# A change to a kernel

A Trainium2 kernel in raw Bass. Each change is traced through the code before it is run; then its result is given, and at the end why.

## The inputs

From the reference program:

~~~python
kernel_name = 'mk_perceiver_d1_seqx_r4_71f5f1'
~~~

The reference program's inputs, by name, type and shape:

~~~text
x: float32 [8, 64, 1024]
ctx_4096: float32 [8, 1024, 1024]
L0_xattn_W_lin1: float32 [128, 512]
L0_xattn_b_lin1: float32 [128]
L0_xattn_W_lin2: float32 [128, 512]
L0_xattn_b_lin2: float32 [128]
L0_xattn_W_conv1: float32 [64, 128]
L0_xattn_W_conv2: float32 [128, 128]
L0_xattn_W_conv3: float32 [64, 256]
L0_attn_scales_q: float32 [8, 4096]
L0_attn_scales_k: float32 [8, 1024]
L0_attn_scales_v: float32 [8, 1024]
L0_attn_scales_o: float32 [32, 1024]
L0_attn_qw_q: int32 [1024, 4096]
L0_attn_qw_k: int32 [1024, 1024]
L0_attn_qw_v: int32 [1024, 1024]
L0_attn_qw_o: int32 [4096, 1024]
L0_ffn_W: float32 [1024, 1024]
L0_ffn_b: float32 [1024]
L0_ffn_A: float32 [1024, 32]
L0_ffn_Bmat: float32 [32, 1024]
L0_ffn_LiMEs: float32 [8, 32]
~~~

## The kernel

This version passes the check below. Parts that the changes do not touch are left out, as marked.

~~~python
from contextlib import ExitStack
import numpy as np
import concourse.bass as bass
from concourse import mybir
ALU = mybir.AluOpType
ACT = mybir.ActivationFunctionType
AX = mybir.AxisListType
F32, F16, BF16, I32 = mybir.dt.float32, mybir.dt.float16, mybir.dt.bfloat16, mybir.dt.int32
NP_BF16 = mybir.dt.np(BF16)
P = 128
B, C, N = 8, 64, 1024
M = 4
KNN = 10
NB = N // P
EPS = 1e-5
WSCALE = 256.0
class Kernel:
    def __init__(self, nc, given):
        self.nc, self.given = nc, given
# ... lines 20 to 27 left out
    def __init__(self, eng, sem, start=0):
        self.eng, self.sem, self.start, self.n = eng, sem, start, 0
# ... lines 30 to 38 left out
    def sb(name, shape, dt=F32):
        return ctx.enter_context(nc.sbuf_tensor(name + tag, shape, dt))
    def ps(name, shape, dt=F32):
        return ctx.enter_context(nc.psum_tensor(name + tag, shape, dt))
    def sem(name):
        k.sems.append(nc.alloc_semaphore(name + tag))
        return k.sems[-1]
    return sb, ps, sem
def curve_keys(k):
    nc = k.nc
    with ExitStack() as ctx:
        sb, ps, sem = placing(k, ctx)
# ... lines 51 to 63 left out
        T = sb("T", [P, 3, M, 64], I32)
        mask = sb("mask", [P, 2, 64], I32)
# ... lines 66 to 84 left out
        with nc.Block() as block:
# ... lines 86 to 117 left out
            def _(v):
# ... lines 119 to 168 left out
                for bit in range(9, 0, -1):
                    low = (1 << bit) - 1
# ... lines 171 to 215 left out
def curve_ranks(k):
    nc = k.nc
    R = B * M
    RING = 4
    with ExitStack() as ctx:
        sb, ps, sem = placing(k, ctx)
# ... lines 222 to 226 left out
        psT = ps("psT", [P, 2, NB, R], F32)
# ... lines 228 to 234 left out
        with nc.Block() as block:
            @block.sync
            def _(sp):
                sp.dma_start(rows[:, :, :], k.d_key.rearrange("h b m n -> (b m) h n")).then_inc(s_rows, 16)
                keyw = k.d_key.rearrange("h b m n -> (b m) h n")
                def load(r, i):
                    sp.dma_start(wide[:, i, :, :], bass.AP(
                        tensor=keyw.tensor, offset=keyw[bass.ds(r, 1), 0:1, 0:1].offset,
                                 ap=[[0, P], [R * N, 2], [1, N]])).then_inc(s_wide[i], 16)
# ... lines 244 to 293 left out
def split_features(k, src, centre, wd, O):
    nc = k.nc
    with ExitStack() as ctx:
        sb, ps, sem = placing(k, ctx)
        hi = sb("hi", [C, 2, N], F16)
# ... lines 299 to 301 left out
        psC = [ps(f"psC{i}", [P, NB * O]) for i in range(2)]
# ... lines 303 to 308 left out
        s_c = sem("s_c")
# ... lines 310 to 313 left out
        with nc.Block() as block:
# ... lines 315 to 329 left out
            def _(v):
                def rest(b):
                    v.wait_ge(s_chi, b + 1)
                    v.tensor_tensor(part(b, 1), psC[b % 2][:, :].rearrange("p (n o) -> p n o", o=O), part(b, 0),
                                    ALU.subtract).then_inc(s_clo, 1)
# ... lines 335 to 385 left out
        sb, ps, sem = placing(k, ctx)
# ... lines 387 to 437 left out
        sb, ps, sem = placing(k, ctx)
        s_w, s_comb, s_hi = sem("s_w"), sem("s_comb"), sem("s_hi")
        lin, win, conv, bias, psN, psD = [], [], [], [], [], []
        for i, (_, _, _, _, O, _, _, _) in enumerate(layers):
# ... lines 442 to 483 left out
GP = 11
ROWS = GP * KNN
STEP = 64
# ... lines 487 to 493 left out
def edge_layer(k, centre, wn, O, maxh, mv):
    nc = k.nc
    with ExitStack() as ctx:
        sb, ps, sem = placing(k, ctx)
# ... lines 498 to 503 left out
        spread = sb("spread", [P, 2, STEP * KNN], F16)
# ... lines 505 to 514 left out
        psS = [ps(f"psS{i}", [P, 512]) for i in range(2)]
# ... lines 516 to 522 left out
        s_S = sem("s_S")
        s_sth = sem("s_sth")
        s_dve = sem("s_dve")
        s_sub = sem("s_sub")
        s_exp = sem("s_exp")
# ... lines 528 to 539 left out
        with nc.Block() as block:
            @block.sync
            def _(sp):
# ... lines 543 to 545 left out
                def load(b, u):
                    for hl in range(2):
                        for c in range(2):
                            at = 4 * hl + 2 * c
                            sp.dma_start(Gs[:, u, hl, c, PAD:PAD + N],
                                         k.d_g[bass.ds(b, 1), at:at + 2].rearrange("o h m c n -> (o h m c) n")
                                         ).then_inc(s_load[u], 16)
                    flat = k.d_f.rearrange("b c n -> (b c) n")
                    for c in range(2):
                        for h in range(2):
                            at = flat[bass.ds(b * C + (32 * c + 16 * h), 16), :]
                            sp.dma_start(fr[64 * h:64 * h + 64, u, c, 0:N],
                                         bass.AP(tensor=at.tensor, offset=at.offset, ap=[[0, M], [N, 16], [1, N]])
                                         ).then_inc(s_load[u], 16)
# ... lines 560 to 611 left out
            def _(pe):
# ... lines 613 to 619 left out
                def scores(n, u, first):
                    pe.wait_ge(s_pool, staged(n))
                    pe.wait_ge(s_sth, 2 * (n + 1))
                    if not first:
                        pe.wait_ge(s_sub, n - 1)
                    at = (n // 2) % (PER // 2) * NS + u * NS
                    pe.matmul(psS[u][0:ROWS, 0:NS], mkl[:, :], mk[:, bass.ds(at, NS)], start=True, stop=False)
                    for g in range(G):
                        for c in range(2):
                            for hl in range(2):
                                last = pe.matmul(psS[u][0:ROWS, 80 * g + 40 * c:80 * g + 40 * c + 40],
                                                 d16[:, u, c, GP * g:GP * g + GP, :],
                                                 sth[:, u, hl, c, GP * g:GP * g + WIN, :],
                                                 start=False, stop=(g == G - 1 and c == 1 and hl == 1))
                    last.then_inc(s_S, 1)
                def turn(n, u, first):
                    pe.wait_ge(s_A, n + 1)
                    if not first:
                        pe.wait_ge(s_AT, n)
                    for g in range(G):
                        last = pe.transpose(psA[:, g // 3, ROWS * (g % 3):ROWS * (g % 3) + ROWS],
                                            A[:, u, g // 2, P * (g % 2):P * (g % 2) + P], k.id32[0:ROWS, 0:ROWS])
                    last.then_inc(s_T, 1)
# ... lines 643 to 691 left out
            def _(act):
# ... lines 693 to 702 left out
                def turned(n, u):
                    act.wait_ge(s_T, n + 1)
                    act.wait_ge(s_Y, n + 1)
                    act.copy(AT[:, u, :].rearrange("p (j n) -> p j n", j=2), psA[:, :, 0:3 * ROWS]).then_inc(s_AT, 1)
                def exps(n, u):
                    act.wait_ge(s_sub, n + 1)
                    act.activation(E[:, u, :, :], E[:, u, :, :], ACT.Exp, scale=0.125).then_inc(s_exp, 1)
# ... lines 710 to 736 left out
            def _(v):
# ... lines 738 to 741 left out
                def soften(n, u):
                    v.wait_ge(s_S, n + 3)
                    S = psS[u][0:ROWS, 0:G * 4 * WIN].rearrange("p (g n h) -> p g h n", n=WIN, h=2)
                    e = E[:, u, :, :, :].rearrange("p g n h -> p g h n")
                    m = top[:, u, :].rearrange("p (g h) -> p g h", h=2)
                    v.tensor_reduce(m, S, AX.X, ALU.max).then_inc(s_dve, 1)
                    v.wait_ge(s_dve, n * EV + 2)
                    v.tensor_tensor(e, S, m.unsqueeze(3).to_broadcast([ROWS, G * 2, 2, WIN]),
                                    ALU.subtract).then_inc(s_sub, 1)
# ... lines 751 to 790 left out
def instance_norm(k, x, mv, hb, O):
    nc = k.nc
    with ExitStack() as ctx:
        sb, ps, sem = placing(k, ctx)
# ... lines 795 to 802 left out
        with nc.Block() as block:
# ... lines 804 to 808 left out
            def _(v):
                ch = Counted(v, s_chain)
                v.tensor_scalar(var[0:O, :], mv[0:O, :, 1], EPS, None, ALU.add).then_inc(s_var, 1)
# ... lines 812 to 839 left out
    for _ in range(3):
# ... lines 841 to 844 left out
def window_masks():
    pick = np.kron(np.eye(GP, dtype=np.float32), np.ones((1, KNN), np.float32))
# ... lines 847 to 862 left out
def points_out(k):
    nc = k.nc
    with ExitStack() as ctx:
        sb, ps, sem = placing(k, ctx)
# ... lines 867 to 877 left out
        with nc.Block() as block:
            @block.sync
            def _(sp):
                sp.dma_start(w3[:, :, :], k.given["w_conv3"].rearrange("(h p) o -> p h o", p=P)).then_inc(s_w3, 16)
                sp.dma_start(xin[:, :, :], k.given["x"].rearrange("b c n -> c b n")).then_inc(s_xin, 16)
# ... lines 883 to 895 left out
            def _(act):
                for b in range(B):
                    act.wait_ge(s_h, b + 1)
                    act.copy(x3[:, b, :].rearrange("c (h n) -> c h n", h=2), psH[b % 2][0:C, :, :]).then_inc(s_ev, 1)
# ... lines 900 to 911 left out
        with nc.Block() as block:
            @block.vector
            def _(v):
                for b in range(B):
                    v.tensor_tensor(x3[:, b, :], x3[:, b, :], xin[:, b, :], ALU.add).then_inc(s_add, 1)
# ... lines 917 to 922 left out
TOK = B * C
TB = TOK // P
KC = N // P
def token_norm(k, X, xh, xl, load):
    nc = k.nc
    with ExitStack() as ctx:
        sb, ps, sem = placing(k, ctx)
# ... lines 930 to 946 left out
        with nc.Block() as block:
# ... lines 948 to 952 left out
            def _(v):
# ... lines 954 to 963 left out
                v.tensor_scalar(var[:, :], mv[:, :, 1], EPS, None, ALU.add).then_inc(s_var, 1)
# ... lines 965 to 974 left out
            def _(act):
                act.wait_ge(s_var, 1)
                act.activation(std[:, :], var[:, :], ACT.Sqrt).then_inc(s_std, 1)
                for c in range(KC):
                    act.wait_ge(s_T, c + 1)
                    act.copy(xh[:, c, :], psX[c % 4][:, :, :].rearrange("p t n -> p (t n)")).then_inc(s_hi, 1)
            @block.tensor
            def _(pe):
                pe.wait_ge(s_xn, TB)
                for c in range(KC):
# ... lines 985 to 989 left out
NH, NKV, HD = 32, 8, 128
REP = NH // NKV
def split_scales(v, ch, dst, src, done):
    for p in range(3):
        for _ in range(p):
            ch.then(v.tensor_copy(dst[p], src[p]))
            ch.then(v.tensor_tensor(src[p], src[p], dst[p], ALU.subtract))
        last = v.tensor_copy(dst[p], src[p])
# ... lines 998 to 1000 left out
def attention(k, xh, xl, ctxh, ctxl):
    nc = k.nc
    with ExitStack() as ctx:
        sb, ps, sem = placing(k, ctx)
# ... lines 1005 to 1012 stand in the diff
            raw = sb1("raw", [96, NH * HD // 4])
            s_pick = sem1("s_pick")
            s_raw = sem1("s_raw")
            s_zero = sem1("s_zero")
            s_sc = sem1("s_sc")
            s_chain = sem1("s_chain")
# ... lines 1019 to 1025 stand in the diff
                            sp.wait_ge(s_sc, i)
                        for p in range(3):
                            sp.dma_start(raw[32 * p:32 * p + KC, :], src).then_inc(s_raw, 16)
                    sp.wait_ge(s_pick, 16)
# ... lines 1030 to 1033 left out
                def _(v):
                    v.wait_ge(s_zero, 1)
                    ch = Counted(v, s_chain)
                    for i in range(6):
                        v.wait_ge(s_raw, 16 * 3 * (i + 1))
                        g = 2 if i < 4 else NKV
                        src = [raw[32 * p:32 * p + KC, :].rearrange("r (g n) -> r g n", g=g) for p in range(3)]
                        if i < 4:
                            dst = [sc[32 * p:32 * p + KC, 2 * i:2 * i + 2, 0:QC] for p in range(3)]
                        else:
                            o = QC + HD * (i - 4)
                            dst = [sc[32 * p:32 * p + KC, :, o:o + HD] for p in range(3)]
                        split_scales(v, ch, dst, src, s_sc)
        wt = sb("wt", [P, 2, QC])
        wh = sb("wh", [P, 2, KC, QC + KV], F16)
        wl = sb("wl", [P, 2, KC, QC + KV], F16)
        cos = sb("cos", [P, C])
# ... lines 1051 to 1060 stand in the diff
        top = sb("top", [P, 2, B])
        tot = sb("tot", [P, 2, B])
        inv = sb("inv", [P, 2, B])
        PT = sb("PT", [P, 2, TB, P])
        psB = [ps(f"psB{i}", [P, 512]) for i in range(2)]
        psP = [ps(f"psP{i}", [P, 512]) for i in range(2)]
        psS = ps("psS", [P, B, C])
        psT = ps("psT", [P, TB, P])
        psC = ps("psC", [P, 2, TB, 2, C])
        s_c = sem("s_c")
        s_wq = [sem("s_wq0"), sem("s_wq1")]
        s_bc = sem("s_bc")
        s_deq = sem("s_deq")
# ... lines 1074 to 1077 left out
        s_qk = sem("s_qk")
        s_vT = sem("s_vT")
        s_tr = sem("s_tr")
        s_V = sem("s_V")
        s_S = sem("s_S")
        s_soft = sem("s_soft")
        s_sub = sem("s_sub")
        s_exp = sem("s_exp")
        s_prob = sem("s_prob")
        s_PT = sem("s_PT")
        s_ctx = sem("s_ctx")
# ... lines 1089 to 1115 stand in the diff
                def spread(g, j, first=False):
# ... lines 1117 to 1125 stand in the diff
                        pe.wait_ge(s_vT, g + 1)
                    elif not (first and slot < 2):
                        pe.wait_ge(s_rope, g * ROT + {0: -1, 1: 0, 2: 1, 4: 2, 5: 3}[slot])
                    o = {0: QC, 1: QC + HD}.get(slot, (slot - 2) * HD)
                    for c in range(KC):
# ... lines 1131 to 1136 stand in the diff
                    if not first:
                        pe.wait_ge(s_PT, 2 * g)
# ... lines 1139 to 1145 stand in the diff
                        pe.wait_ge(s_qk, (g + 1) * ROT)
                    if not (first and h == 0):
                        pe.wait_ge(s_sub, 2 * g + h)
# ... lines 1149 to 1155 stand in the diff
                    pe.wait_ge(s_prob, 2 * g + (h + 1))
                    if h == 0:
                        pe.wait_ge(s_V, g + 1)
                    else:
                        pe.wait_ge(s_PT, 2 * g + 1)
# ... lines 1161 to 1217 stand in the diff
                    H = HD // 2
                    v.tensor_tensor(rc[:, n % 2, :, :], x, cb, ALU.mult)
                    v.tensor_tensor(rs[0:H, n % 2, :, :], x[H:P], tb[H:P], ALU.mult)
                    v.tensor_tensor(rs[H:P, n % 2, :, :], x[0:H], tb[0:H], ALU.mult).then_inc(s_rope, 1)
# ... lines 1222 to 1236 stand in the diff
                    v.wait_ge(s_ch, 2 * g + (h + 1))
                    for r in range(2):
                        hi, lo = (c[:, bass.ds(g * REP + 2 * h, 2), :]
                                  .rearrange("p x (t r s) -> p r x t s", r=2, s=C)[:, r] for c in (ctxh, ctxl))
# ... lines 1241 to 1310 stand in the diff
                    c, o, w = block_of(j)
# ... lines 1312 to 1340 stand in the diff
    with ExitStack() as ctx:
        sb, ps, sem = placing(k, ctx)
# ... lines 1343 to 1348 stand in the diff
        wh = sb("wh", [P, 4, W], F16)
        wl = sb("wl", [P, 4, W], F16)
        psB = [ps(f"psB{i}", [P, 512]) for i in range(2)]
        psO = [ps(f"psO{i}", [P, 512]) for i in range(TB)]
# ... lines 1353 to 1356 left out
        s_bc = sem("s_bc")
        s_deq = sem("s_deq")
        s_hi = sem("s_hi")
        s_lo = sem("s_lo")
# ... lines 1361 to 1366 stand in the diff
        def blocks(eng, each, begin=None, end=None):
            with eng.Fori(0, 2) as hf:
                if begin:
                    begin(hf)
                with eng.Fori(0, 2) as q:
                    for i in range(2 * OCT):
                        each(hf, q, i, hf * HALF + q * (2 * OCT) + i)
                if end:
                    end(hf)
        with nc.Block() as block:
            @block.sync
# ... lines 1378 to 1383 stand in the diff
                    if o >= 2:
                        sp.wait_ge(s_deq, OCT * (o - 1))
                    sp.dma_start(ow[:, o % 2, :, :], wo[:, o % 4 * OCT:o % 4 * OCT + OCT, o // 4 * W:o // 4 * W + W]
# ... lines 1387 to 1393 stand in the diff
                    pe.matmul(psB[i % 2][:, :], pickf[:, bass.ds(h * P, P)], sc[:, bass.ds(col, W)],
                              start=True, stop=True).then_inc(s_bc, 1)
                def clear(start):
# ... lines 1397 to 1402 left out
                def each(hf, q, i, J):
                    pe.wait_ge(s_deq, J + 1)
                    spread(i, (J + 2) % HALF, (J + 2) // HALF * W)
                    pe.wait_ge(s_lo, J + (AHEAD + 1))
                    h = q * (2 * OCT) + i
                    for b in range(TB):
                        hi, lo = (c[:, bass.ds(h * TOK + P * b, P)] for c in cf)
                        for x, w in ((hi, wh), (lo, wh), (hi, wl)):
# ... lines 1411 to 1416 stand in the diff
                blocks(pe, each, begin, lambda hf: clear(False).then_inc(s_half, 1))
            @block.vector
            def _(v):
# ... lines 1420 to 1423 left out
                split_scales(v, ch, [sc[32 * p:32 * p + NH, 0:N] for p in range(3)],
                             [raw[32 * p:32 * p + NH, :] for p in range(3)], s_sc)
                def each(hf, q, i, J):
# ... lines 1427 to 1430 left out
                    v.scalar_tensor_tensor(wt[:, i % AHEAD, :], ow[:, i // OCT, i % OCT, :], 8.0, psB[i % 2][:, :],
                                           ALU.subtract, ALU.mult).then_inc(s_deq, 1)
                def end(hf):
                    v.wait_ge(s_half, hf + 1)
                    for b in range(TB):
                        x = X[:, b, bass.ds(hf * W, W)]
                        v.scalar_tensor_tensor(x, psO[b][:, :], 1 / WSCALE, x, ALU.mult, ALU.add).then_inc(s_x, 1)
# ... lines 1438 to 1440 left out
            def _(act):
                def each(hf, q, i, J):
                    act.wait_ge(s_deq, J + 1)
                    act.wait_ge(s_mm, J + 1)
                    act.copy(wh[:, i % AHEAD, :], wt[:, i % AHEAD, :]).then_inc(s_hi, 1)
# ... lines 1446 to 1457 left out
def feed_forward(k, X, xh, xl):
    nc = k.nc
    with ExitStack() as ctx:
        sb, ps, sem = placing(k, ctx)
# ... lines 1462 to 1485 left out
        s_c = sem("s_c")
# ... lines 1487 to 1508 left out
        with nc.Block() as block:
            @block.sync
            def _(sp):
                sp.dma_start(bias[:, :], k.given["ffn_b"].partition_broadcast(P)).then_inc(s_c, 16)
                sp.dma_start(bm[:, :], k.given["ffn_Bmat"]).then_inc(s_c, 16)
                sp.dma_start(lim[:, :], k.given["ffn_lim"]).then_inc(s_c, 16)
                sp.dma_start(limT[:, :], k.given["ffn_limT"]).then_inc(s_c, 16)
                sp.dma_start(odd[:, :], k.given["c_odd"]).then_inc(s_c, 16)
                for c in range(KC):
                    if c >= 2:
                        sp.wait_ge(s_lo, c - 1)
                    sp.dma_start(w[:, c % 2, 0:N], k.given["ffn_WT"][c * P:(c + 1) * P, :]).then_inc(s_w[c % 2], 16)
                    sp.dma_start(w[:, c % 2, N:WA], k.given["ffn_A"][c * P:(c + 1) * P, :]).then_inc(s_w[c % 2], 16)
# ... lines 1522 to 1527 left out
            def _(act):
# ... lines 1529 to 1534 left out
                act.activation(e[:, :, :], e[:, :, :], ACT.Exp).then_inc(s_act, 1)
                act.wait_ge(s_need, 2)
                act.activation(g[:, :, :], g[:, :, :], ACT.Sigmoid, scale=2.0).then_inc(s_act, 1)
            @block.gpsimd
            def _(pool):
                pool.wait_ge(s_mx, 1)
                pool.partition_all_reduce(mxa[:, :], mx[:, :], P, bass.bass_isa.ReduceOp.max).then_inc(s_all, 1)
            @block.tensor
            def _(pe):
                trio = ((xh, wh), (xl, wh), (xh, wl))
                pe.wait_ge(s_lo, KC)
# ... lines 1546 to 1550 left out
                for i, (b, h) in enumerate(tiles):
# ... lines 1552 to 1559 left out
                    if i == 0:
                        pe.wait_ge(s_zT, 1)
                        pe.wait_ge(s_c, 16 * 5)
# ... lines 1563 to 1579 left out
            def _(v):
# ... lines 1581 to 1585 left out
                v.wait_ge(s_c, 16 * 5)
                def hidden(i):
                    b, h = tiles[i]
                    v.wait_ge(s_h, i + 1)
                    v.scalar_tensor_tensor(H[:, b, 512 * h:512 * h + 512], psH[i % 4][:, :], 1 / WSCALE,
                                           bias[:, 512 * h:512 * h + 512], ALU.mult, ALU.add).then_inc(s_H, 1)
# ... lines 1592 to 1640 left out
                for i, (b, h) in enumerate(tiles):
                    v.wait_ge(s_dl, i + 1)
                    x = X[:, b, 512 * h:512 * h + 512]
                    v.tensor_tensor(x, x, psH[i % 4][:, :], ALU.add).then_inc(s_y, 1)
def constants(k):
    with k.nc.semaphore("s_const") as s_const, k.nc.Block() as block:
        @block.sync
        def _(sp):
            pairs = ((k.id32, k.given["c_id32"]), (k.id16, k.given["c_id16"]), (k.ramp, k.given["c_ramp"]))
            for dst, src in pairs:
                sp.dma_start(dst[:, :], src).then_inc(s_const, 16)
# ... lines 1652 to 1658 left out
def build(nc, given):
    k = Kernel(nc, given)
    with ExitStack() as ctx:
        sb, ps, sem = placing(k, ctx)
        k.id32 = sb("id32", [P, P])
        k.id16 = sb("id16", [P, P], F16)
        with ExitStack() as first:
# ... lines 1666 to 1671 left out
            outputs = (C, 2 * C)
# ... lines 1673 to 1676 left out
            combine_weights(k, [(given[f"lin{i + 1}"], given[f"win{i + 1}"], given[f"w_conv{i + 1}"],
                                 given[f"b_lin{i + 1}"], O, wn[i], wd[i], hb[i]) for i, O in enumerate(outputs)])
            curve_keys(k)
            curve_ranks(k)
            for i, (O, src) in enumerate(zip(outputs, (k.F, k.M2))):
                with ExitStack() as layer:
                    sb, ps, sem = placing(k, layer)
                    centre = sb("centre", [P, B * NB, 2, O], F16)
                    with ExitStack() as turned:
                        sb, ps, sem = placing(k, turned)
                        k.fT = sb("fT", [P, B, NB, P], F16)
                        split_features(k, src, centre, wd[i], O)
# ... lines 1689 to 1696 left out
        with ExitStack() as second:
            sb, ps, sem = placing(k, second)
            xh = sb("xh", [P, KC, TOK], F16)
            xl = sb("xl", [P, KC, TOK], F16)
# ... lines 1701 to 1707 stand in the diff
            X = sb("X", [P, TB, N])
            out_projection(k, X, ctxh, ctxl)
            token_norm(k, X, xh, xl, False)
            feed_forward(k, X, xh, xl)
def rope_tables():
    inv = 1.0 / np.float32(10000.0) ** (np.arange(0, HD, 2, dtype=np.float32) / np.float32(HD))
    angle = np.arange(C, dtype=np.float32)[:, None] * inv.astype(np.float32)
    cos, sin = np.cos(angle).T.astype(np.float32), np.sin(angle).T.astype(np.float32)
    scale = np.float32(1 / WSCALE)
    return np.concatenate([cos, cos]) * scale, np.concatenate([sin, -sin]) * scale
def kernel(**inputs):
# ... lines 1719 to 1721 left out
    pick = np.zeros((96, 32, P), np.float32)
    for r in range(96):
        pick[r, r % 32] = WSCALE
    q, s = np.meshgrid(np.arange(P) % C, np.arange(C), indexing="ij")
    mkl, mkr = window_masks()
    cos, sin = rope_tables()
    arrays = {
        "x": a["x"], "coords": a["ctx_4096"][:, 0:3, :],
        "sq": a["L0_attn_scales_q"], "sk": a["L0_attn_scales_k"], "sv": a["L0_attn_scales_v"],
        "so": a["L0_attn_scales_o"], "qw_q": a["L0_attn_qw_q"], "qw_k": a["L0_attn_qw_k"],
# ... lines 1732 to 1756 left out
~~~

## The check

Each version is built for the chip and then run in the instruction-level simulator with its race detector on. The run must end, and the outputs must be finite and agree with the reference within bounds. A version can fail by a data race, a semaphore race, a deadlock, NaN or inf, wrong values, a read of memory that it has not written, or a refusal by the build. The simulator fills memory that was never written with NaN and refuses most reads of bytes that still belong to an earlier tile.

## Change 1, to the kernel above

~~~diff
--- before.py
+++ after.py
@@ -1005,8 +1005,10 @@
         QC, KV = REP * HD, 2 * HD
         NBLK = 2 * KC
         ROT = 1 + REP
-        qw = sb("qw", [P, 2, KC // 2, QC], I32)
-        kvw = sb("kvw", [P, 2, KC // 2, KV], I32)
+        PAIRS = KC // 2
+        qw = sb("qw", [P, 2, 2, QC], I32)
+        kvw = sb("kvw", [P, 2, 2, KV], I32)
+        pick = sb("pick", [96, KC, P], BF16)
         sc = sb("sc", [96, NKV, QC + KV], BF16)
         with ExitStack() as scales:
             sb1, _, sem1 = placing(k, scales)
@@ -1019,7 +1021,7 @@
             with nc.Block() as block:
                 @block.sync
                 def _(sp):
-                    sp.dma_start(k.pick[:, :, :], k.given["c_pick"]).then_inc(s_pick, 16)
+                    sp.dma_start(pick[:, :, :], k.given["c_pick"][:, 0:KC, :]).then_inc(s_pick, 16)
                     parts = [k.given["sq"][:, 1024 * i:1024 * i + 1024] for i in range(4)] + [k.given["sk"], k.given["sv"]]
                     for i, src in enumerate(parts):
                         if i:
@@ -1051,10 +1053,10 @@
         sin = sb("sin", [P, C])
         rc = sb("rc", [P, 2, B, C])
         rs = sb("rs", [P, 2, B, C])
-        kr = sb("kr", [P, B, C])
-        qr = sb("qr", [P, B, REP, C])
+        kr = sb("kr", [P, 2, B, C])
+        qr = sb("qr", [P, 2, B, REP, C])
         vT = sb("vT", [P, TOK])
-        V = sb("V", [P, TB, HD])
+        V = sb("V", [P, 2, TB, HD])
         mask = sb("mask", [P, C], BF16)
         idb = sb("idb", [P, P], BF16)
         Pr = sb("Pr", [P, 2, B, C])
@@ -1089,27 +1091,30 @@
         s_ch = sem("s_ch")
         s_cl = sem("s_cl")
         def block_of(j):
-            half, r = divmod(j, KC)
-            c = half * (KC // 2) + r % (KC // 2)
-            return (c, 0, QC) if r < KC // 2 else (c, QC, KV)
+            pair, r = divmod(j, 4)
+            return (2 * pair + r % 2, 0, QC) if r < 2 else (2 * pair + r % 2, QC, KV)
         with nc.Block() as block:
             @block.sync
             def _(sp):
-                def load(g, half):
-                    c = slice(half * (KC // 2), (half + 1) * (KC // 2))
-                    sp.dma_start(qw[:, half, :, :], k.given["qw_q"].rearrange("(c p) n -> p c n", p=P)
-                                 [:, c, bass.ds(g * QC, QC)]).then_inc(s_wq[half], 16)
+                def load(g, pair):
+                    c, u = slice(2 * pair, 2 * pair + 2), pair % 2
+                    sp.dma_start(qw[:, u, :, :], k.given["qw_q"].rearrange("(c p) n -> p c n", p=P)
+                                 [:, c, bass.ds(g * QC, QC)]).then_inc(s_wq[u], 16)
                     for i, w in enumerate((k.given["qw_k"], k.given["qw_v"])):
-                        sp.dma_start(kvw[:, half, :, HD * i:HD * i + HD], w.rearrange("(c p) n -> p c n", p=P)
-                                     [:, c, bass.ds(g * HD, HD)]).then_inc(s_wq[half], 16)
-                for half in range(2):
-                    load(0, half)
-                for dst, src in ((cos, k.given["c_cos"]), (sin, k.given["c_sin"]), (mask, k.given["c_causal"]), (idb, k.given["c_idb"])):
-                    sp.dma_start(dst[:, :], src).then_inc(s_c, 16)
+                        sp.dma_start(kvw[:, u, :, HD * i:HD * i + HD], w.rearrange("(c p) n -> p c n", p=P)
+                                     [:, c, bass.ds(g * HD, HD)]).then_inc(s_wq[u], 16)
+                def reload(g, pair):
+                    sp.wait_ge(s_deq, g * NBLK + 4 * (pair - 1))
+                    load(g, pair)
+                for pair in range(2):
+                    load(0, pair)
+                for dst, src in ((cos, "c_cos"), (sin, "c_sin"), (mask, "c_causal"), (idb, "c_idb")):
+                    sp.dma_start(dst[:, :], k.given[src]).then_inc(s_c, 16)
+                for pair in range(2, PAIRS):
+                    reload(0, pair)
                 with sp.Fori(1, NKV) as g:
-                    for half in range(2):
-                        sp.wait_ge(s_deq, g * NBLK + (half - 1) * KC)
-                        load(g, half)
+                    for pair in range(PAIRS):
+                        reload(g, pair)
             @block.tensor
             def _(pe):
                 scf = sc[:, :, :].rearrange("r g n -> r (g n)")
@@ -1117,9 +1122,10 @@
                     if not first:
                         pe.wait_ge(s_deq, g * NBLK + (j - 1))
                     c, o, w = block_of(j)
-                    pe.matmul(psB[j % 2][:, 0:w], k.pick[:, c, :], scf[:, bass.ds(g * (QC + KV) + o, w)],
+                    pe.matmul(psB[j % 2][:, 0:w], pick[:, c, :], scf[:, bass.ds(g * (QC + KV) + o, w)],
                               start=True, stop=True).then_inc(s_bc, 1)
-                def project(g, u, slot, first):
+                def project(g, u, slot, first, js):
+                    js = list(js)
                     if slot == 0:
                         pe.wait_ge(s_lo, (g + 1) * NBLK)
                     if slot == 3:
@@ -1131,6 +1137,8 @@
                         for i, (w, x) in enumerate(((wh, xh), (wh, xl), (wl, xh))):
                             last = pe.matmul(psP[slot % 2][:, :], w[:, u, c, o:o + HD], x[:, c, :],
                                              start=(c == 0 and i == 0), stop=(c == KC - 1 and i == 2))
+                        if c % 2 == 1 and js:
+                            spread(g + 1, js.pop(0))
                     last.then_inc(s_pr, 1)
                 def values(g, first):
                     pe.wait_ge(s_vT, g + 1)
@@ -1139,7 +1147,7 @@
                     for b in range(TB):
                         last = pe.transpose(psT[:, b, :], vT[:, b * P:(b + 1) * P], k.id32[:, :])
                     last.then_inc(s_tr, 1)
-                def scores(g, h, first):
+                def scores(g, u, h, first):
                     if first and h == 0:
                         pe.wait_ge(s_c, 64)
                     if h == 0:
@@ -1149,7 +1157,7 @@
                     pe.matmul(psS[:, :, :], idb[:, :], mask[:, :].unsqueeze(1).to_broadcast([P, B, C]),
                               start=True, stop=False)
                     for b in range(B):
-                        last = pe.matmul(psS[:, b, :], qr[:, b, 2 * h:2 * h + 2, :], kr[:, b, :],
+                        last = pe.matmul(psS[:, b, :], qr[:, u, b, 2 * h:2 * h + 2, :], kr[:, u, b, :],
                                          start=False, stop=(b == B - 1))
                     last.then_inc(s_S, 1)
                 def turn(g, h):
@@ -1161,57 +1169,68 @@
                     for b in range(TB):
                         last = pe.transpose(psT[:, b, :], Pr[:, h, 2 * b:2 * b + 2, :], k.id32[:, :])
                     last.then_inc(s_tr, 1)
-                def context(g, h, first):
+                def context(g, u, h, first):
                     pe.wait_ge(s_PT, 2 * g + (h + 1))
                     if not (first and h == 0):
                         pe.wait_ge(s_cl, 2 * g + h)
                     for b in range(B):
                         r = slice(C * (b % 2), C * (b % 2) + C)
-                        last = pe.matmul(psC[:, b % 2, b // 2, :, :], V[r, b // 2, :], PT[r, h, b // 2, :],
+                        last = pe.matmul(psC[:, b % 2, b // 2, :, :], V[r, u, b // 2, :], PT[r, h, b // 2, :],
                                          start=True, stop=True)
                     last.then_inc(s_ctx, 1)
-                def head(g, u, first, ahead):
-                    j = iter(range(NBLK))
-                    def some(n):
-                        for _ in range(n if ahead else 0):
-                            spread(g + 1, next(j))
-                    for slot in range(2 + REP):
-                        project(g, u, slot, first)
-                        if slot == 2:
-                            values(g, first)
-                        some(2)
-                    scores(g, 0, first)
-                    some(1)
-                    scores(g, 1, first)
-                    some(1)
-                    for h in range(2):
-                        turn(g, h)
-                        context(g, h, first)
-                        some(1)
+                def head(g, u, attend, ahead):
+                    a, w, first = g - 1, 1 - u, attend == "first"
+                    js = [range(a, b) if ahead else () for a, b in
+                          ((0, 2), (2, 5), (5, 8), (8, 11), (11, 14), (14, 16))]
+                    project(g, u, 0, not attend, js[0])
+                    if attend:
+                        scores(a, w, 0, first)
+                    project(g, u, 1, not attend, js[1])
+                    if attend:
+                        scores(a, w, 1, first)
+                    project(g, u, 2, not attend, js[2])
+                    if attend:
+                        turn(a, 0)
+                    project(g, u, 3, not attend, js[3])
+                    if attend:
+                        context(a, w, 0, first)
+                        turn(a, 1)
+                    project(g, u, 4, not attend, js[4])
+                    values(g, not attend)
+                    if attend:
+                        context(a, w, 1, first)
+                    project(g, u, 5, not attend, js[5])
                 for j in range(NBLK):
                     spread(0, j, j < 2)
-                head(0, 0, True, True)
-                with pe.Fori(0, (NKV - 2) // 2) as t:
-                    head(2 * t + 1, 1, False, True)
-                    head(2 * t + 2, 0, False, True)
-                head(NKV - 1, 1, False, False)
+                head(0, 0, None, True)
+                head(1, 1, "first", True)
+                with pe.Fori(1, NKV // 2 - 1) as t:
+                    head(2 * t, 0, "later", True)
+                    head(2 * t + 1, 1, "later", True)
+                head(NKV - 2, 0, "later", True)
+                head(NKV - 1, 1, "later", False)
+                for h in range(2):
+                    scores(NKV - 1, 1, h, False)
+                for h in range(2):
+                    turn(NKV - 1, h)
+                    context(NKV - 1, 1, h, False)
             @block.vector
             def _(v):
                 def dequant(g, j, first=False):
                     c, o, w = block_of(j)
-                    half = j // KC
-                    if j % KC == 0:
-                        v.wait_ge(s_wq[half], g * 48 + 48)
+                    pair = j // 4
+                    if j % 4 == 0:
+                        v.wait_ge(s_wq[pair % 2], g * 96 + (pair // 2 + 1) * 48)
                     v.wait_ge(s_bc, g * NBLK + (j + 1))
                     if not (first and j < 2):
                         v.wait_ge(s_lo, g * NBLK + (j - 1))
-                    v.scalar_tensor_tensor(wt[:, j % 2, 0:w], (qw if o == 0 else kvw)[:, half, c % (KC // 2), :], 8.0,
+                    v.scalar_tensor_tensor(wt[:, j % 2, 0:w], (qw if o == 0 else kvw)[:, pair % 2, c % 2, :], 8.0,
                                            psB[j % 2][:, 0:w], ALU.subtract, ALU.mult).then_inc(s_deq, 1)
                 def rotate(g, n, first):
                     slot = (0, 2, 3, 4, 5)[n]
                     v.wait_ge(s_pr, g * (2 + REP) + (slot + 1))
                     if not (first and n < 2):
-                        v.wait_ge(s_qk, g * ROT + (n - 1))
+                        v.wait_ge(s_qk, g * ROT + max(n - 1, 0))
                     x = psP[slot % 2][:, :].rearrange("p (b s) -> p b s", s=C)
                     cb = cos[:, :].unsqueeze(1).to_broadcast([P, B, C])
                     tb = sin[:, :].unsqueeze(1).to_broadcast([P, B, C])
@@ -1222,15 +1241,15 @@
                 def soften(g, h):
                     v.wait_ge(s_S, 2 * g + (h + 1))
                     v.tensor_reduce(top[:, h, :], psS[:, :, :], AX.X, ALU.max).then_inc(s_soft, 1)
-                    v.wait_ge(s_soft, 6 * g + (h + 1))
+                    v.wait_ge(s_soft, 6 * g + (3 * h + 1))
                     v.tensor_tensor(Pr[:, h, :, :], psS[:, :, :], top[:, h, :].unsqueeze(2).to_broadcast([P, B, C]),
                                     ALU.subtract).then_inc(s_sub, 1)
                 def probabilities(g, h):
                     v.wait_ge(s_exp, 2 * g + (h + 1))
                     v.tensor_reduce(tot[:, h, :], Pr[:, h, :, :], AX.X, ALU.add).then_inc(s_soft, 1)
-                    v.wait_ge(s_soft, 6 * g + (2 * h + 3))
+                    v.wait_ge(s_soft, 6 * g + (3 * h + 2))
                     v.reciprocal(inv[:, h, :], tot[:, h, :]).then_inc(s_soft, 1)
-                    v.wait_ge(s_soft, 6 * g + (2 * h + 4))
+                    v.wait_ge(s_soft, 6 * g + (3 * h + 3))
                     v.tensor_tensor(Pr[:, h, :, :], Pr[:, h, :, :], inv[:, h, :].unsqueeze(2).to_broadcast([P, B, C]),
                                     ALU.mult).then_inc(s_prob, 1)
                 def rest(g, h):
@@ -1241,70 +1260,109 @@
                         last = v.tensor_tensor(lo, psC[:, r, :, :, :].rearrange("p t x s -> p x t s"), hi,
                                                ALU.subtract)
                     last.then_inc(s_cl, 1)
-                def head(g, first, ahead):
-                    j = iter(range(NBLK))
-                    def some(n):
-                        for _ in range(n if ahead else 0):
-                            dequant(g + 1, next(j))
-                    for slot in range(2 + REP):
-                        if slot != 1:
-                            rotate(g, (0, None, 1, 2, 3, 4)[slot], first)
-                        some(2)
-                    soften(g, 0)
-                    some(1)
-                    soften(g, 1)
-                    some(1)
-                    probabilities(g, 0)
-                    probabilities(g, 1)
-                    for h in range(2):
-                        rest(g, h)
-                        some(1)
+                def head(g, attend, ahead):
+                    a, first = g - 1, not attend
+                    def some(js):
+                        for j in js if ahead else ():
+                            dequant(g + 1, j)
+                    rotate(g, 0, first)
+                    if attend:
+                        soften(a, 0)
+                    some((0, 1, 2))
+                    if attend:
+                        probabilities(a, 0)
+                    some((3, 4))
+                    if attend:
+                        soften(a, 1)
+                    some((5,))
+                    if attend:
+                        probabilities(a, 1)
+                    some((6, 7))
+                    rotate(g, 1, first)
+                    some((8, 9, 10))
+                    rotate(g, 2, first)
+                    some((11,))
+                    if attend:
+                        rest(a, 0)
+                    some((12, 13))
+                    rotate(g, 3, first)
+                    if attend:
+                        rest(a, 1)
+                    some((14, 15))
+                    rotate(g, 4, first)
                 for j in range(NBLK):
                     dequant(0, j, True)
                 v.wait_ge(s_c, 64)
-                head(0, True, True)
+                head(0, False, True)
                 with v.Fori(1, NKV - 1) as g:
-                    head(g, False, True)
-                head(NKV - 1, False, False)
+                    head(g, True, True)
+                head(NKV - 1, True, False)
+                soften(NKV - 1, 0)
+                probabilities(NKV - 1, 0)
+                soften(NKV - 1, 1)
+                probabilities(NKV - 1, 1)
+                for h in range(2):
+                    rest(NKV - 1, h)
             @block.scalar
             def _(act):
                 def high(g, u, j):
                     c, o, w = block_of(j)
                     act.wait_ge(s_deq, g * NBLK + (j + 1))
                     act.copy(wh[:, u, c, o:o + w], wt[:, j % 2, 0:w]).then_inc(s_hi, 1)
-                def head(g, u, ahead):
-                    j = iter(range(NBLK))
-                    def some(n):
-                        for _ in range(n if ahead else 0):
-                            high(g + 1, 1 - u, next(j))
-                    some(2)
+                def exps(g, h):
+                    act.wait_ge(s_sub, 2 * g + (h + 1))
+                    act.activation(Pr[:, h, :, :], Pr[:, h, :, :], ACT.Exp, scale=float(HD) ** -0.5
+                                   ).then_inc(s_exp, 1)
+                def turned(g, h):
+                    act.wait_ge(s_tr, 3 * g + (h + 2))
+                    act.copy(PT[:, h, :, :], psT[:, :, :]).then_inc(s_PT, 1)
+                def outputs(g, h):
+                    act.wait_ge(s_ctx, 2 * g + (h + 1))
+                    for r in range(2):
+                        hi = (ctxh[:, bass.ds(g * REP + 2 * h, 2), :]
+                              .rearrange("p x (t r s) -> p r x t s", r=2, s=C)[:, r])
+                        last = act.copy(hi, psC[:, r, :, :, :].rearrange("p t x s -> p x t s"))
+                    last.then_inc(s_ch, 1)
+                def head(g, u, attend, ahead):
+                    a = g - 1
+                    def some(js):
+                        for j in js if ahead else ():
+                            high(g + 1, 1 - u, j)
+                    if attend:
+                        exps(a, 0)
+                    some((0, 1, 2, 3, 4))
                     act.wait_ge(s_pr, g * (2 + REP) + 2)
                     act.mul(vT[:, :], psP[1][:, :], 1 / WSCALE).then_inc(s_vT, 1)
-                    some(2)
+                    if attend:
+                        exps(a, 1)
+                    some((5, 6, 7))
+                    if attend:
+                        turned(a, 0)
+                    some((8, 9, 10))
+                    if attend:
+                        outputs(a, 0)
+                        turned(a, 1)
+                    some((11,))
                     act.wait_ge(s_tr, 3 * g + 1)
-                    act.copy(V[:, :, :], psT[:, :, :]).then_inc(s_V, 1)
-                    some(8)
-                    for h in range(2):
-                        act.wait_ge(s_sub, 2 * g + (h + 1))
-                        act.activation(Pr[:, h, :, :], Pr[:, h, :, :], ACT.Exp, scale=float(HD) ** -0.5).then_inc(s_exp, 1)
-                        some(1)
-                    for h in range(2):
-                        act.wait_ge(s_tr, 3 * g + (h + 2))
-                        act.copy(PT[:, h, :, :], psT[:, :, :]).then_inc(s_PT, 1)
-                        act.wait_ge(s_ctx, 2 * g + (h + 1))
-                        for r in range(2):
-                            hi = (ctxh[:, bass.ds(g * REP + 2 * h, 2), :]
-                                  .rearrange("p x (t r s) -> p r x t s", r=2, s=C)[:, r])
-                            last = act.copy(hi, psC[:, r, :, :, :].rearrange("p t x s -> p x t s"))
-                        last.then_inc(s_ch, 1)
-                        some(1)
+                    act.copy(V[:, u, :, :], psT[:, :, :]).then_inc(s_V, 1)
+                    some((12, 13))
+                    if attend:
+                        outputs(a, 1)
+                    some((14, 15))
                 for j in range(NBLK):
                     high(0, 0, j)
-                head(0, 0, True)
-                with act.Fori(0, (NKV - 2) // 2) as t:
-                    head(2 * t + 1, 1, True)
-                    head(2 * t + 2, 0, True)
-                head(NKV - 1, 1, False)
+                head(0, 0, False, True)
+                head(1, 1, True, True)
+                with act.Fori(1, NKV // 2 - 1) as t:
+                    head(2 * t, 0, True, True)
+                    head(2 * t + 1, 1, True, True)
+                head(NKV - 2, 0, True, True)
+                head(NKV - 1, 1, True, False)
+                for h in range(2):
+                    exps(NKV - 1, h)
+                for h in range(2):
+                    turned(NKV - 1, h)
+                    outputs(NKV - 1, h)
             @block.gpsimd
             def _(pool):
                 def low(g, u, j):
@@ -1312,29 +1370,25 @@
                     pool.wait_ge(s_hi, g * NBLK + (j + 1))
                     pool.tensor_tensor(wl[:, u, c, o:o + w], wt[:, j % 2, 0:w], wh[:, u, c, o:o + w],
                                        ALU.subtract).then_inc(s_lo, 1)
-                def add(g, n, first):
+                def add(g, u, n, first):
                     if n == 0 and not first:
-                        pool.wait_ge(s_S, 2 * g)
+                        pool.wait_ge(s_S, 2 * g - 2)
                     pool.wait_ge(s_rope, g * ROT + (n + 1))
-                    pool.tensor_tensor(kr[:, :, :] if n == 0 else qr[:, :, n - 1, :], rc[:, n % 2, :, :],
+                    pool.tensor_tensor(kr[:, u, :, :] if n == 0 else qr[:, u, :, n - 1, :], rc[:, n % 2, :, :],
                                        rs[:, n % 2, :, :], ALU.add).then_inc(s_qk, 1)
                 def head(g, u, first, ahead):
-                    j = iter(range(NBLK))
-                    def some(n):
-                        for _ in range(n if ahead else 0):
-                            low(g + 1, 1 - u, next(j))
-                    add(g, 0, first)
-                    some(4)
-                    for n in range(1, 1 + REP):
-                        add(g, n, first)
-                        some(2)
-                    some(4)
+                    for n, js in enumerate((range(8), (8, 9, 10), (11, 12, 13), (14, 15), ())):
+                        add(g, u, n, first)
+                        for j in js if ahead else ():
+                            low(g + 1, 1 - u, j)
                 for j in range(NBLK):
                     low(0, 0, j)
                 head(0, 0, True, True)
-                with pool.Fori(0, (NKV - 2) // 2) as t:
+                head(1, 1, True, True)
+                with pool.Fori(1, NKV // 2 - 1) as t:
+                    head(2 * t, 0, False, True)
                     head(2 * t + 1, 1, False, True)
-                    head(2 * t + 2, 0, False, True)
+                head(NKV - 2, 0, False, True)
                 head(NKV - 1, 1, False, False)
 def out_projection(k, X, ctxh, ctxl):
     nc = k.nc
@@ -1343,6 +1397,7 @@
         OCT, W, HALF = 8, 512, NH
         ow = sb("ow", [P, 2, OCT, W], I32)
         raw = sb("raw", [96, N])
+        pick = sb("pick", [96, NH, P], BF16)
         sc = sb("sc", [96, 3 * W], BF16)
         zero = sb("zero", [P, W], F16)
         wt = sb("wt", [P, 4, W])
@@ -1361,6 +1416,7 @@
         s_mm = sem("s_mm")
         s_half = sem("s_half")
         s_zero = sem("s_zero")
+        s_pick = sem("s_pick")
         s_xin = sem("s_xin")
         s_x = sem("s_x")
         AHEAD = 4
@@ -1378,6 +1434,7 @@
             def _(sp):
                 for p in range(3):
                     sp.dma_start(raw[32 * p:32 * p + NH, :], k.given["so"]).then_inc(s_raw, 16)
+                sp.dma_start(pick[:, :, :], k.given["c_pick"]).then_inc(s_pick, 16)
                 sp.dma_start(X[:, :, :], k.d_x1.rearrange("(t p) n -> p t n", p=P)).then_inc(s_xin, 16)
                 wo = k.given["qw_o"].rearrange("(h p) n -> p h n", p=P)
                 for o in range(8):
@@ -1387,7 +1444,7 @@
                                  ).then_inc(s_ow[o % 2], 16)
             @block.tensor
             def _(pe):
-                pickf = k.pick[:, :, :].rearrange("r h n -> r (h n)")
+                pickf = pick[:, :, :].rearrange("r h n -> r (h n)")
                 cf = [c[:, :, :].rearrange("p h n -> p (h n)") for c in (ctxh, ctxl)]
                 pe.sem_inc(s_mm, AHEAD)
                 def spread(i, h, col):
@@ -1411,6 +1468,7 @@
                             mm = pe.matmul(psO[b][:, :], x, w[:, i % AHEAD, :], start=False, stop=False)
                     mm.then_inc(s_mm, 1)
                 pe.wait_ge(s_zero, 1)
+                pe.wait_ge(s_pick, 16)
                 pe.wait_ge(s_sc, 1)
                 for J in range(2):
                     spread(J, J, 0)
@@ -1701,7 +1759,6 @@
             with ExitStack() as rows:
                 sb1, _, _ = placing(k, rows)
                 token_norm(k, sb1("X", [P, TB, N]), xh, xl, True)
-            k.pick = sb("pick", [96, 32, P], BF16)
             ctxh = sb("ctxh", [P, NH, TOK], F16)
             ctxl = sb("ctxl", [P, NH, TOK], F16)
             attention(k, xh, xl, ctxh, ctxl)
~~~

### Trace

Step 1. Hunks in order.
- `qw`, `kvw` shrink to two pairs of chunks. A local `pick` [96, 8, 128] replaces `k.pick`, and its DMA takes `[:, 0:KC, :]`.
- `kr`, `qr`, `V` gain a slot dimension of 2.
- `block_of`, `load`, `reload`: ring over `s_wq[u]`, `s_deq`.
- `project` takes `js` and issues `spread` inside its loop (psB beside psP).
- `scores`, `context` index `u`. PE `head` runs attention of group g-1 inside projections of g.
- DVE: `dequant`, the `rotate` wait, `s_soft` counts, new `head` and tail.
- ACT and Pool: new heads. `add` waits on `s_S` at `2 * g - 2`.
- `out_projection`: own `pick`, `s_pick`. `k.pick` is removed.

Step 2. Space. Per partition: qw -8192, kvw -4096, k.pick -8192, pick +2048, kr +2048, qr +8192, V +2048, net -6144 bytes. `out_projection` gains 8192 and loses 8192. PSUM is psB 2, psP 2, psS 1, psT 1, psC 2: eight banks, unchanged.

Step 3. Is `pick` written before use, with enough columns? The host sets `pick[r, r % 32]`, and attention's c is at most 7, so 0:8 is enough. Its DMA is followed by `sp.wait_ge(s_pick, 16)` inside the scales block. In `out_projection`, PE has `pe.wait_ge(s_pick, 16)` before the first `spread`, and `pickf` names the local tensor. All 32 columns are loaded there.

Step 4. Weight ring. `block_of(0..3)` gives chunks 0, 1 for q, then 0, 1 for kv; j=15 gives chunk 7 kv. All 16 blocks are distinct, and `c % 2` equals r % 2, the slot loaded. `reload(g, pair)` overwrites the pair two earlier, whose last dequant is number 16g+4(pair-1), exactly the wait: reload(0,2) waits 4; reload(1,0) waits 12; reload(7,3) waits 120. Each load adds 48, two per u per group, so `g * 96 + (pair // 2 + 1) * 48` is 48, 96, then 144. Could a later load's increments meet an earlier wait? The later load is issued only after dequants that themselves passed that wait, so no.

Step 5. Spread inside an open psP group. `start=True` clears bits only in the bank it writes, and psB is another bank. psB[j%2] is freed by dequant j-2, count g*16+j-1, as waited. `last` stays the slot's final matmul, and at most three js fit the four odd c. The ranges cover 0 to 15.

Step 6. wh and wl slot 1-u was read by project(g-1). `high(g+1, 1-u, 0)` waits on `s_deq`, which waits on `s_bc` from a spread in head g, behind all of project(g-1). The Trainium skill's TensorE page states that matmuls complete in program order, so this is ordered. wt[j%2] is guarded by `s_lo` at j-1.

Step 7. rc and rs. ROT is 5, so n=4 and the next group's n=0 share slot 0. The new wait gives 5g for n=0, which includes add(g-1, 4). For n=1 it is 5g and the need is 5g-1; for n=2 it is 5g+1, add(g,0). psP: slot 0 needs rope 5g-1, slot 1 5g, slot 2 5g+1, slot 3 vT, slot 4 5g+2, slot 5 5g+3. These match the table.

Step 8. kr/qr[u] are rewritten at g and were read by scores(g-2). Those two end at s_S = 2(g-2)+2 = 2g-2, the wait. Groups 0 and 1 pass `first` True: `head(1, 1, True, True)`. The scores of g-1 wait on `s_qk` at g*5.

Step 9. psT order on PE is now values(0)=1, turn(0,0)=2, turn(0,1)=3, values(1)=4. ACT waits for turned(0,h) at h+2 and for V(1) at 4, so the numbers hold, and at the end turn(7,0) is 23. Bank reuse: turn(a,0) waits `s_V` a+1, turn(a,1) `s_PT` 2a+1, values(g) `s_PT` 2g, which is 2a+2. Does V[u] get overwritten early? Its last reader is context(g-2,1) in head g-1, before values(g) on PE, whose `s_tr` gates the ACT write. PT[h] is rewritten after turn(a,h), itself behind context(a-1,h). vT is rewritten after project slot 1, behind values(g-1).

Step 10. s_soft. The order is now soften 0, probabilities 0, soften 1, probabilities 1: increments 1; 2,3; 4; 5,6. The waits 3h+1, 3h+2, 3h+3 match, and the tail uses the same order. Pr[h] is rewritten by soften after `s_S`, issued behind turn(a-1,h). psS is protected by `s_sub` 2a+h; psC by `s_cl` 2a+h, with only context(0,0) exempt.

Step 11. Deadlock in a middle head, g=3, a=2. PE P0 spreads 0,1, then scores(2,0). DVE rotates 0, softens, dequants 0 and 1; ACT exps(2,0), high 0; Pool add 0, low 0; DVE dequant 2 needs bc of spread 2 in P1, whose wait is deq 1. Spread 4 needs dequant 2, which precedes `probabilities(a, 0)`. P1 ends, scores(2,1) runs on `s_sub` 5. Dequants 3,4 have their spreads. Soften(2,1) precedes dequant 5, and spread 7 in P2 needs dequant 5. ACT after high 4 waits P1, then exps(2,1), high 5, so low 5 and dequant 7 follow.

Step 12. Continuing: turn(2,0) has s_prob 5. P3's spread 10 needs dequant 8, behind rotate 1, which needs P2: done. Dequant 10 needs low 8, which needs add 1 (rotate 1) and high 8 behind turned(2,0): satisfied. P4's spread 13 needs dequant 11, behind rotate 2 (P3) and before `rest(a, 0)`; low 9 is free. Dequant 13 needs low 11, thus add 2 and high 11 behind outputs(2,0) and turned(2,1), both issued by PE before P4. V(3) needs values(3) after P4. rest(2,1) needs outputs(2,1), behind high 13, whose dequant comes earlier. Dequants 14, 15 need spreads in P5, gated by rotate 2 and dequants 12, 13. Rotate 4 needs P5 and add 2. No cycle closes.

Step 13. Ends. Head 0 drops attention and keeps the same interleave. Heads 1, then t=1,2 giving 2 to 5, then 6, 7 match on PE, ACT and Pool; DVE runs 1 to 6 then 7. In the tail, PE scores(7,1) waits s_sub 15, from soften(7,0), and DVE reaches soften(7,1) after exps(7,0): fine. turn, context, turned, outputs, rest alternate on h with context(7,1) waiting s_cl 15.

Step 14. Operands keep their engines: Pool touches only SBUF, fp32 PSUM reads are as before, and the new slices are plain. Lines such as 1397 to 1402 are left out, but need nothing new from the change. The riskiest access is psT shared by turns of g-1 and values of g, closed by `pe.wait_ge(s_PT, 2 * g)` and `s_V`. Next comes rc slot 0 across groups, closed by `max(n - 1, 0)`. The forecast is a pass; the remaining doubt is in unseen lines and the builder's handling of `g - 1` expressions.

Verdict before the run: it passes the check (chance of passing: 88 in 100).

### Result

The version passed the check.

## Why change 1 passed

A near version failed with a data race:

~~~text
RaceCondition: Single-core race (core 0)
WRITE(rc_23) without proper synchronization with prior op READ(rc_23) which is Pool instruction #949, but this WRITE is only synchronized with Pool instructions through #948.
Prior Instruction I-9227 :  PL TensorTensor wait:S[s_rope_23]>=5 out=[dt.float32@qr_23_set+192:[[4096, 128], [256, 8], [1, 64]]] in=[dt.float32@rc_23_set:[[1024, 128], [1, 512]], dt.float32@rs_23_set:[[1024, 128], [1, 512]]] op=AluOpType.add  update:S[s_qk_23]++1
[cut]
~~~

From that version to this one:

~~~diff
--- before.py
+++ after.py
@@ -1231,5 +1231,5 @@
                     v.wait_ge(s_pr, g * (2 + REP) + (slot + 1))
                     if not (first and n < 2):
-                        v.wait_ge(s_qk, g * ROT + (n - 1))
+                        v.wait_ge(s_qk, g * ROT + max(n - 1, 0))
                     x = psP[slot % 2][:, :].rearrange("p (b s) -> p b s", s=C)
                     cb = cos[:, :].unsqueeze(1).to_broadcast([P, B, C])
~~~

The easiest place to break is slot 0 of `rc` and `rs` across groups. ROT is 5, so `rotate(g-1, 4)` and `rotate(g, 0)` both use `n % 2` = 0, and the last reader is `add(g-1, 4)`, which brings `s_qk` to 5g. The old wait, `g * ROT + (n - 1)`, gave only 5g-1 at n=0.

In the kernel before the change that was enough. `soften` of group g-1 came before `rotate(g, 0)` on the vector queue; it waits on `s_S`, and those scores wait on `s_qk` at `(g + 1) * ROT`, all five adds. The new head puts `rotate(g, 0)` ahead of `soften(a, 0)`, so that chain is gone, and `max(n - 1, 0)` replaces it with a wait for 5g.

The near version's message shows the missing edge. The reader waits `s_rope_23` >= 5 and writes `qr` at +192, so it is `add(0, 3 + 1)`, n=4 of group 0. The write is likely `rotate(1, 0)`, waiting for 4. Instruction #948 is then likely the `low` with j=15, printed just before that add and already ordered through `s_lo` and `s_pr`. The deciding rule is the message's: a write must be synchronized with the earlier read. The thresholds come from the code.

On a chip. No chip run of this version is shown, and a pass in the simulator leaves that open.

The trace in hindsight. The forecast was right. Step 7 decided it: "The new wait gives 5g for n=0, which includes add(g-1, 4)", and the need for n=0 is exactly 5g. It did not say that moving `soften` behind `rotate(g, 0)` made the exact wait necessary. Step 14 ranked `psT` above `rc` as the riskiest access; the near run shows that `rc` was where one count decided the result. Its remark on hidden lines rested on left-out code. The pass settles, for the simulator, the doubts over those lines and over the builder's `g - 1` expressions.

To carry over. When a software pipeline moves a consumer behind the next group's producer, recompute each slot-reuse wait at the group boundary, including any that had been covered only through the moved consumer's own waits. With an odd number of steps on two slots, step 0 reuses the slot of the previous group's last step.
